# A change to a kernel

A Trainium2 kernel in raw Bass. Each change is traced through the code before it is run; then its result is given, and at the end why.

## The inputs

The reference program's inputs, by name, type and shape:

~~~text
L0_attn_x: float32 [1, 2048, 128]
L0_attn_W1: float32 [128, 512]
L0_attn_b1: float32 [512]
L0_attn_W2: float32 [128, 128]
L0_attn_b2: float32 [128]
L0_attn_gamma: float32 [128]
L0_attn_beta: float32 [128]
L0_ffn_w_gate: float32 [352, 128]
L0_ffn_w_up: float32 [352, 128]
L0_ffn_w_down: float32 [128, 352]
~~~

## The kernel

This version passes the check below.

~~~python
from contextlib import ExitStack
import concourse.bass as bass
from concourse import mybir
F32 = mybir.dt.float32
BF16 = mybir.dt.bfloat16
U32 = mybir.dt.uint32
ALU = mybir.AluOpType
ACT = mybir.ActivationFunctionType
AX_X = mybir.AxisListType.X
P = 128
EPS = 1e-5
BLOCK = 16
FP4_MAX = 6.0
SCALE_MIN = 1e-12
JUST_BELOW = 1.0 - 2.0 ** -22
UP = 2.0 ** 8
EXPONENT = 0x7F800000
MAGIC = (22 << 23) | 0x400000
MAGIC_MIN = 1.5 * 2.0 ** 22 * UP
Q_TERMS = (0, 0, 1, 1, 0, 2)
K_TERMS = (0, 1, 0, 1, 2, 0)
WIDTHS = (256,) * 6 + (128,) * 4
class Count:
    def __init__(self):
        self.n = 0
    def next(self):
        self.n += 1
        return self.n
def build(nc, x, W1, b1, W2, b2, gamma, beta, w_gate, w_up, w_down, out):
    _, S, D = x.shape
    FF = w_gate.shape[0]
    HD = 8
    CH = 512
    NCH = S // CH
    KT = S // P
    TPC = CH // P
    SLOTS = 8
    M = 4
    FEAT = 3
    PARTS = 5
    TERMS = len(Q_TERMS)
    RING = 3
    SB = 3
    LAG = 2
    WARM_UP = 6
    KEEP_WARM = {"xqT": 22, "gate": 2, "hqT": 17, "down": 1}
    FT = [(0, P), (P, P), (2 * P, FF - 2 * P)]
    NBF = FF // BLOCK
    NBD = D // BLOCK
    assert D == P and len(FT) == 3 and sum(WIDTHS) == S
    x_v = x[0].rearrange("(t p) d -> p t d", p=P)
    out_v = out[0].rearrange("(t p) d -> p t d", p=P)
    Q0 = [sum(WIDTHS[:c]) for c in range(len(WIDTHS))]
    STEPS = [(c, g, i) for c, w in enumerate(WIDTHS) for g in range(M * w // CH) for i in range(KT)]
    BEGIN = [STEPS.index((c, 0, 0)) for c in range(len(WIDTHS))] + [len(STEPS)]
    M_ORDER = (0, 2, 1, 3)
    def ms(c, g):
        per = CH // WIDTHS[c]
        return M_ORDER[g * per:(g + 1) * per]
    def group(c, g, a):
        some = ms(c, g)
        return [(m, b) for m in some[a * len(some) // 2:(a + 1) * len(some) // 2] for b in range(2)]
    AV = [6 + c % 2 for c in range(len(WIDTHS))]
    def spare_bank(at):
        return 13 - AV[STEPS[at - LAG][0]] if at >= LAG else 7
    PREP_AT = {2: ("k", 1280), 5: ("v", 2), 7: ("k", 1792), 9: ("v", 3), 11: ("u", 0), 13: ("q", 256),
               15: ("u", 1), 17: ("q", 512), 19: ("u", 2), 21: ("q", 1024), 23: ("u", 3), 25: ("q", 1536),
               27: ("w2", 0), 29: ("gate", 0), 31: ("up", 0), 33: ("down", 0)}
    TAIL = KT - 1
    WIDE, DENSE = KT - 6, KT - 2
    EVEN = {"y": 3, "xqT": 7, "gate": 9, "up": 11, "hqT": 15, "down": 17}
    ODD = {"y": 18, "xqT": 22, "gate": 24, "up": 26, "hqT": 30, "down": 31}
    TILE_AT = {t: (BEGIN[t // 2 + 1], ODD if t % 2 else EVEN) for t in range(WIDE)}
    for t in range(WIDE, DENSE):
        TILE_AT[t] = (BEGIN[WIDE // 2 + 1] + LAG + 12 * (t - WIDE),
                      {"y": 0, "xqT": 4, "gate": 5, "up": 7, "hqT": 10, "down": 11})
    TILE_AT[DENSE] = (BEGIN[-2] + LAG, {"y": 1, "xqT": 5, "gate": 6, "up": 8, "hqT": 12})
    JOB_AT = {at: (kind, i, None) for at, (kind, i) in PREP_AT.items()}
    for t, (base, offsets) in TILE_AT.items():
        JOB_AT |= {base + d: (kind, 0, t) for kind, d in offsets.items()}
    JOBS = [JOB_AT[at] for at in sorted(JOB_AT)]
    JOB_BANK = [spare_bank(at) for at in sorted(JOB_AT)]
    job_no = {job: k for k, job in enumerate(JOBS)}
    ACT_JOBS = [k for k, (kind, i, tile) in enumerate(JOBS)
                if kind in ("k", "q", "v", "u") or (kind == "gate" and tile is not None)]
    VEC_JOBS = [k for k in range(len(JOBS)) if k not in ACT_JOBS]
    def chunk_of(tile):
        return max(c for c in range(len(WIDTHS)) if Q0[c] <= tile * P)
    UNITS = [("k", 0, 256), ("q", 0, 256), ("k", 256, 512), ("k", 768, 512), ("k", 1280, 512), ("k", 1792, 256),
             ("q", 256, 256), ("q", 512, 512), ("q", 1024, 512), ("q", 1536, 512)]
    unit_no = {unit[:2]: n for n, unit in enumerate(UNITS)}
    with ExitStack() as ctx:
        def sb(name, shape, dt=F32):
            return ctx.enter_context(nc.sbuf_tensor(name, shape, dt))
        def sem(name):
            return ctx.enter_context(nc.semaphore(name))
        ps = ctx.enter_context(nc.psum_tensor("ps", [P, 8, CH], F32))
        ident = sb("ident", [P, P])
        mean_mat = sb("mean_mat", [P, P])
        ones_row = sb("ones_row", [1, P])
        minus_half = sb("minus_half", [P, 1])
        eps_col = sb("eps_col", [P, 1])
        zeros = sb("zeros", [P, CH], BF16)
        table_probe = sb("table_probe", [P, 1])
        x_sb = sb("x_sb", [P, KT, D])
        w1_sb = sb("w1_sb", [D, 4 * D])
        w1_qk = sb("w1_qk", [D, 2, D])
        b1_col = sb("b1_col", [P, 3])
        BV = 3 * 32
        b1v_rows = sb("b1v_rows", [BV, D])
        b1v_resid = sb("b1v_resid", [BV, D])
        b1v_parts = sb("b1v_parts", [BV, 3, D], BF16)
        ones_bf16 = sb("ones_bf16", [BV, P], BF16)
        w2_sb = sb("w2_sb", [D, D])
        b2_row = sb("b2_row", [1, D])
        gamma_col = sb("gamma_col", [P, 1])
        beta_col = sb("beta_col", [P, 1])
        beta_mat = sb("beta_mat", [P, P])
        w2_gamma = sb("w2_gamma", [D, D])
        w2_centred = sb("w2_centred", [D, D])
        y_bias = sb("y_bias", [P, D])
        wgate_n = sb("wgate_n", [P, 3, D])
        wup_n = sb("wup_n", [P, 3, D])
        wdown_n = sb("wdown_n", [P, FF])
        wgate_t = sb("wgate_t", [D, FF])
        wup_t = sb("wup_t", [D, FF])
        wdown_t = sb("wdown_t", [P, 3, D])
        xT = sb("xT", [D, S])
        feat = sb("feat", [P, FEAT, CH])
        parts = sb("parts", [P, PARTS, 3, CH], BF16)
        uT = sb("uT", [P, S])
        v_sb = sb("v_sb", [P, 2, TPC * D])
        v_pad = sb("v_pad", [P, KT, M, D])
        k_stack = sb("k_stack", [P, SLOTS, S], BF16)
        q_stack = sb("q_stack", [P, SLOTS, S], BF16)
        attn = sb("attn", [P, RING, 2, 2, CH])
        zu = sb("zu", [P, CH])
        class Rows:
            def __init__(self, buffers):
                (self.stats, self.mv, self.ve, self.rstd, self.amax, self.scale, self.rscale, self.x1p,
                 self.x1, self.xn, self.magic, self.gate, self.hqT, self.x2) = buffers
        shapes = {"stats": [P, 6], "mv": [P, 3, 2], "ve": [P, 1], "rstd": [P, 3], "amax": [P, NBF],
                  "scale": [P, NBF], "rscale": [P, NBF], "x1p": [P, D], "x1": [P, D],
                  "xn": [P, FF], "magic": [P, FF], "gate": [P, FF], "hqT": [P, 3, P], "x2": [P, D]}
        ROWS = [Rows([sb(f"{name}_{k}", shape) for name, shape in shapes.items()]) for k in "ab"]
        TAIL_ROWS = ROWS[TAIL % 2]
        xqT = sb("xqT", [D, 2, P])
        TAIL_Z, TAIL_Y, TAIL_XQT, TAIL_GATE, TAIL_UP, TAIL_DOWN = 6, 5, 6, 0, 1, 6
        TAIL_HQT, BEFORE_TAIL_DOWN = (4, 0, 5), 4
        x_loaded = [sem(f"x_loaded{n}") for n in range(5)]
        zeros_ready, ident_ready, consts_ready = sem("zeros_ready"), sem("ident_ready"), sem("consts_ready")
        b1_rows_loaded, b1_permuted, b1_made = sem("b1_rows_loaded"), sem("b1_permuted"), sem("b1_made")
        b1_ready = sem("b1_ready")
        b1v_loaded, b1v_ready = sem("b1v_loaded"), sem("b1v_ready")
        w1_kq_loaded, w1_uv_loaded, w1_k_ready = sem("w1_kq_loaded"), sem("w1_uv_loaded"), sem("w1_k_ready")
        w1_q_ready, w_loaded = sem("w1_q_ready"), sem("w_loaded")
        head_mm, head_act = sem("head_mm"), sem("head_act")
        split_done = sem("split_done")
        stack_zeroed, v_zeroed_early, v_zeroed, v_padded = (sem("stack_zeroed"), sem("v_zeroed_early"), sem("v_zeroed"),
                                                            sem("v_padded"))
        stacked = [sem(f"stacked{n}") for n in range(len(UNITS))]
        stacked_by_pool = [sem(f"stacked_by_pool{n}") for n in range(3)]
        scores_ready, attn_ready = sem("scores_ready"), sem("attn_ready")
        av_done, av_taken = sem("av_done"), sem("av_taken")
        job_made, job_by_act, job_by_vec = sem("job_made"), sem("job_by_act"), sem("job_by_vec")
        w2_ready, wq_ready = sem("w2_ready"), sem("wq_ready")
        vec_order, pool_order = sem("vec_order"), sem("pool_order")
        var_ready, rstd_ready = sem("var_ready"), sem("rstd_ready")
        xq_ready, hq_ready = sem("xq_ready"), sem("hq_ready")
        before_tail_down, tail_z, tail_y = sem("before_tail_down"), sem("tail_z"), sem("tail_y")
        tail_xqT, tail_xqT_copied = sem("tail_xqT"), sem("tail_xqT_copied")
        tail_gate, tail_silu, tail_up = sem("tail_gate"), sem("tail_silu"), sem("tail_up")
        tail_hqT, tail_hqT_by_act, tail_hqT_by_vec = sem("tail_hqT"), sem("tail_hqT_by_act"), sem("tail_hqT_by_vec")
        tail_x1, tail_down = sem("tail_x1"), sem("tail_down")
        x2_ready, out_written = sem("x2_ready"), [sem(f"out_written{k}") for k in "ab"]
        HEAD = [("xT", 0, 256, 0), ("k", 0, 256, 1), ("q", 0, 256, 2), ("xT", 256, 512, 3), ("xT", 768, 512, 4),
                ("k", 256, 512, 5), ("xT", 1280, 512, 7), ("xT", 1792, 256, 0), ("v", 0, 512, 6),
                ("k", 768, 512, 7), ("v", 512, 512, 6)]
        B1U_BANK = 2
        head_last = {job[3]: n for n, job in enumerate(HEAD)}
        head_no = {job[:2]: n for n, job in enumerate(HEAD)}
        X_LOADS = [(job[1], job[2]) for job in HEAD if job[0] == "xT"]
        xT_all = max(n for n, job in enumerate(HEAD) if job[0] == "xT") + 1
        W_LOADS = 9
        block = ctx.enter_context(nc.Block())
        b1_rows, b1_rows_by_feature = ROWS[1].gate[0:4, 0:D], ROWS[1].magic[0:4, 0:D]
        def zero_rows(eng, n):
            kind, start, w = UNITS[n]
            to = k_stack if kind == "k" else q_stack
            for t in range(TERMS, HD):
                eng.dma_start(to[t::8, :, start:start + w], zeros[:, 0:w]).then_inc(stacked[n], 16)
        def stack(eng, n, chosen=range(TERMS), by_pool=False):
            done = stacked_by_pool[n] if by_pool else stacked[n]
            kind, start, w = UNITS[n]
            to, terms = (k_stack, K_TERMS) if kind == "k" else (q_stack, Q_TERMS)
            for part in range(3):
                eng.wait_ge(split_done, 3 * n + part + 1)
                for t in (t for t in chosen if terms[t] == part):
                    eng.dma_start(to[t::8, :, start:start + w], parts[:, n % PARTS, part, 0:w]).then_inc(done, 16)
        SHARES = [((0, 1, 4), (2, 5, 3)), ((0, 2, 5), (1, 4, 3)), ((0, 1, 4), (2, 5, 3))]
        BY_DMA = [len(SHARES[0][0]), len(SHARES[1][0]), len(SHARES[2][0]) + HD - TERMS]
        def wait_stack(eng, n):
            if n < len(SHARES):
                eng.wait_ge(stacked[n], 16 * BY_DMA[n])
                eng.wait_ge(stacked_by_pool[n], 16 * len(SHARES[n][1]))
            else:
                eng.wait_ge(stacked[n], 16 * HD)
        def w1_by_feature(i):
            src = w1_sb[:, (2 + i) * D:(3 + i) * D].rearrange("k (h s d) -> k h d s", h=2, d=HD)
            return w1_qk[:, i, :].rearrange("k (h d s) -> k h d s", h=2, d=HD), src
        def load_x(sp, n):
            tiles = slice(X_LOADS[n][0] // P, (X_LOADS[n][0] + X_LOADS[n][1]) // P)
            sp.dma_start(x_sb[:, tiles, :], x_v[:, tiles, :]).then_inc(x_loaded[n], 16)
        @block.sync
        def _(sp):
            load_x(sp, 0)
            sp.dma_start(b1_rows, b1.rearrange("(a n) -> a n", a=4)).then_inc(b1_rows_loaded, 16)
            load_x(sp, 1)
            load_x(sp, 2)
            sp.wait_ge(zeros_ready, 1)
            for n in range(3, len(X_LOADS)):
                load_x(sp, n)
            zero_rows(sp, unit_no[("k", 256)])
            sp.wait_ge(stack_zeroed, 2)
            for n in range(3):
                stack(sp, n, SHARES[n][0])
            for start in (768, 1280, 1792):
                zero_rows(sp, unit_no[("k", start)])
                stack(sp, unit_no[("k", start)])
            for n in range(unit_no[("q", 256)], len(UNITS)):
                zero_rows(sp, n)
                stack(sp, n)
            for n in range(KT):
                sp.wait_ge(x2_ready, n + 1)
                sp.dma_start(out_v[:, n, :], ROWS[n % 2].x2[:, :]).then_inc(out_written[n % 2], 16)
            for k in range(2):
                sp.wait_ge(out_written[k], 16 * (KT // 2))
        @block.gpsimd
        def _(pool):
            order = Count()
            def link(ins):
                ins.then_inc(pool_order, 1)
                pool.wait_ge(pool_order, order.next())
            link(pool.memset(ident[:, :], 0.0))
            pool.affine_select(out=ident[:, :], in_=ident[:, :], compare_op=ALU.not_equal, fill=1.0,
                               base=0, pattern=[[-1, P]], channel_multiplier=1).then_inc(ident_ready, 1)
            pool.memset(v_pad[:, 0:TPC, :, :], 0.0).then_inc(v_zeroed_early, 1)
            pool.memset(ones_row[:, :], 1.0)
            pool.memset(mean_mat[:, :], 1.0 / D)
            pool.memset(minus_half[:, :], -0.5)
            pool.memset(eps_col[:, :], EPS)
            pool.memset(beta_mat[:, :], 1.0).then_inc(consts_ready, 1)
            pool.wait_ge(b1v_loaded, 3 * 16)
            link(pool.tensor_copy(b1v_parts[:, 0, :], b1v_rows[:, :]))
            link(pool.tensor_tensor(b1v_resid[:, :], b1v_rows[:, :], b1v_parts[:, 0, :], ALU.subtract))
            link(pool.tensor_copy(b1v_parts[:, 1, :], b1v_resid[:, :]))
            link(pool.tensor_tensor(b1v_parts[:, 2, :], b1v_resid[:, :], b1v_parts[:, 1, :], ALU.subtract))
            link(pool.tensor_copy(b1v_parts[32:33, 0, :], b1v_parts[32:33, 1, :]))
            pool.tensor_copy(b1v_parts[64:65, 0, :], b1v_parts[64:65, 2, :]).then_inc(b1v_ready, 1)
            pool.wait_ge(stack_zeroed, 2)
            for n in range(3):
                stack(pool, n, SHARES[n][1], by_pool=True)
            def pad_v(c):
                if c:
                    pool.wait_ge(v_zeroed, c)
                else:
                    pool.wait_ge(v_zeroed_early, 1)
                if ("v", c * CH) in head_no:
                    pool.wait_ge(head_act, head_no[("v", c * CH)] + 1)
                else:
                    pool.wait_ge(job_by_act, ACT_JOBS.index(job_no[("v", c, None)]) + 1)
                for m in range(M):
                    src = v_sb[:, c % 2, :].rearrange("p (t j n) -> p t j n", t=TPC, j=4)
                    to = v_pad[:, c * TPC:(c + 1) * TPC, m, :].rearrange("p t (j n) -> p t j n", j=4)
                    cols = slice(m * HD, (m + 1) * HD)
                    last = pool.tensor_copy(to[:, :, :, cols], src[:, :, :, cols])
                last.then_inc(v_padded, 1)
            pad_v(0)
            loads = [(w2_sb[:, :], W2), (gamma_col[:, :], gamma.rearrange("(p a) -> p a", a=1)),
                     (beta_col[:, :], beta.rearrange("(p a) -> p a", a=1)),
                     (b2_row[:, :], b2.rearrange("(a n) -> a n", a=1))]
            for to, w in ((wgate_n, w_gate), (wup_n, w_up)):
                loads += [(to[:, 0:2, :], w[0:2 * P, :].rearrange("(t p) d -> p t d", p=P)),
                          (to[0:FT[2][1], 2, :], w[2 * P:FF, :])]
            loads.append((wdown_n[:, :], w_down))
            assert len(loads) == W_LOADS
            with nc.allow_non_contiguous_dma(reason="gamma and beta onto partitions"):
                for to, frm in loads:
                    pool.dma_start(to, frm).then_inc(w_loaded, 16)
            pad_v(1)
            pad_v(2)
            pad_v(3)
            var_no = Count()
            def rstd(r, which):
                pool.wait_ge(var_ready, var_no.next())
                link(pool.tensor_tensor(r.ve[:, :], r.mv[:, which, 1:2], eps_col[:, :], ALU.add))
                pool.tensor_tensor(r.rstd[:, which:which + 1], r.ve[:, :], minus_half[:, :],
                                   ALU.pow).then_inc(rstd_ready, 1)
            for tile in range(TAIL - 1):
                for which in range(3):
                    rstd(ROWS[tile % 2], which)
            before = ROWS[(TAIL - 1) % 2]
            rstd(before, 0)
            rstd(before, 1)
            rstd(TAIL_ROWS, 0)
            rstd(before, 2)
            rstd(TAIL_ROWS, 1)
            rstd(TAIL_ROWS, 2)
        @block.tensor
        def _(pe):
            def mm(to, lhsT, rhs, start=True, stop=True):
                return pe.matmul(to, lhsT, rhs, start=start, stop=stop, skip_group_check=True)
            def columns(n, strips):
                step = 32 if strips else n
                return [slice(a, min(a + step, n)) for a in range(0, n, step)]
            def mm_rows(bank, a, lhsT, rhs, n, m=P, strips=True, **kw):
                for rows in columns(m, strips):
                    last = mm(ps[rows, bank, a:a + n], lhsT[:, rows], rhs, **kw)
                return last
            def turn(bank, a, src, n, m=P):
                return pe.transpose(ps[0:m, bank, a:a + n], src[:, 0:m], ident[0:n, 0:n])
            def turn_in_strips(bank, a, src):
                return mm_rows(bank, a, src, ident[:, :], P)
            def project(bank, kind, start, w, strips=True):
                weights = {"u": w1_sb[:, 0:D], "q": w1_qk[:, 0, :], "k": w1_qk[:, 1, :]}[kind]
                return mm_rows(bank, 0, weights, xT[:, start:start + w], w, strips=strips)
            def project_v(bank, c, strips=True):
                for i in range(TPC):
                    t = (c * TPC + i) * P
                    mm_rows(bank, i * P, xT[:, t:t + P], w1_sb[:, D:2 * D], P, strips=strips, start=(i == 0), stop=False)
                return mm_rows(bank, 0, ones_bf16, b1v_parts[:, 0:1, :].broadcast_to([BV, TPC, D]), CH, strips=strips,
                               start=False)
            pe.wait_ge(zeros_ready, 1)
            for _ in range(WARM_UP):
                mm(ps[:, 7, :], zeros[:, 0:P], zeros[:, :])
            pe.wait_ge(ident_ready, 1)
            before = {}
            for n, (kind, start, w, bank) in enumerate(HEAD):
                if bank in before:
                    pe.wait_ge(head_act, before[bank] + 1)
                before[bank] = n
                if kind == "xT":
                    pe.wait_ge(x_loaded[X_LOADS.index((start, w))], 16)
                    for i in range(w // P):
                        last = pe.transpose(ps[:, bank, i * P:(i + 1) * P], x_sb[:, start // P + i, :], ident[:, :])
                else:
                    pe.wait_ge(head_act, max(k for k, job in enumerate(HEAD)
                                             if job[0] == "xT" and job[1] < start + w) + 1)
                    if kind == "v":
                        pe.wait_ge(b1_ready, 1)
                        pe.wait_ge(b1v_ready, 1)
                        pe.wait_ge(w1_uv_loaded, 16)
                        last = project_v(bank, start // CH, strips=False)
                    else:
                        pe.wait_ge(w1_k_ready if kind == "k" else w1_q_ready, 1)
                        last = project(bank, kind, start, w, strips=False)
                last.then_inc(head_mm, 1)
                if n == 0:
                    pe.wait_ge(b1_permuted, 1)
                    mm(ps[:, 6, 1:3], b1_rows_by_feature, ident[0:4, 2:4]).then_inc(b1_made, 1)
                elif (kind, start) == ("k", 256):
                    mm(ps[:, B1U_BANK, 0:1], b1_rows, ident[0:4, 0:1]).then_inc(b1_made, 1)
            pe.wait_ge(head_act, xT_all)
            pe.wait_ge(b1_ready, 2)
            def wait_stacked(c, g, i):
                if c == g == 0 and ("k", i * P) in unit_no:
                    wait_stack(pe, unit_no[("k", i * P)])
                if g == i == 0 and ("q", Q0[c]) in unit_no:
                    wait_stack(pe, unit_no[("q", Q0[c])])
            def scores(at):
                c, g, i = STEPS[at]
                w = WIDTHS[c]
                wait_stacked(c, g, i)
                for a in range(2):
                    n = 2 * at + a
                    bank = 2 * (n % SB)
                    if n >= SB:
                        pe.wait_ge(attn_ready, n - SB + 1)
                    else:
                        pe.wait_ge(head_act, max(head_last[bank], head_last[bank + 1]) + 1)
                    for k, (m, b) in enumerate(group(c, g, a)):
                        for half in range(2):
                            rows = slice(64 * half, 64 * half + 64)
                            last = mm(ps[:, bank + half, k * w:(k + 1) * w],
                                      k_stack[rows, M * b + m, i * P:(i + 1) * P],
                                      q_stack[rows, M * b + m, Q0[c]:Q0[c] + w])
                    last.then_inc(scores_ready, 1)
            def times_v(at):
                c, g, i = STEPS[at]
                w = WIDTHS[c]
                if c == g == 0 and i % TPC == 0:
                    pe.wait_ge(v_padded, i // TPC + 1)
                if g == i == 0:
                    wait_spare(AV[c], at + LAG)
                for a in range(2):
                    pe.wait_ge(attn_ready, 2 * at + a + 1)
                    for k, (m, b) in enumerate(group(c, g, a)):
                        for half in range(2):
                            cols = slice(32 * (2 * half + b), 32 * (2 * half + b) + 32)
                            last = mm(ps[cols, AV[c], 0:w], v_pad[:, i, m, cols],
                                      attn[:, at % RING, a, half, k * w:(k + 1) * w],
                                      start=(m == M_ORDER[0] and i == 0), stop=(m == M_ORDER[-1] and i == KT - 1))
                last.then_inc(av_done, 1)
            def wait_job(k):
                if k in ACT_JOBS:
                    pe.wait_ge(job_by_act, ACT_JOBS.index(k) + 1)
                else:
                    pe.wait_ge(job_by_vec, VEC_JOBS.index(k) + 1)
            def wait_spare(bank, at):
                ks = [k for k, (a, b) in enumerate(zip(sorted(JOB_AT), JOB_BANK)) if b == bank and a < at]
                if ks:
                    wait_job(ks[-1])
                else:
                    pe.wait_ge(head_act, head_last[bank] + 1)
            def job(at):
                kind, i, tile = JOB_AT[at]
                k = job_no[(kind, i, tile)]
                bank = JOB_BANK[k]
                if k:
                    wait_job(k - 1)
                else:
                    pe.wait_ge(head_act, head_last[bank] + 1)
                if at >= BEGIN[1] + LAG:
                    pe.wait_ge(av_taken, STEPS[at - LAG][0])
                if tile is not None:
                    last = behind(kind, tile, bank)
                elif kind == "u":
                    last = project(bank, kind, i * CH, CH)
                elif kind in ("q", "k"):
                    last = project(bank, *UNITS[unit_no[(kind, i)]])
                elif kind == "v":
                    last = project_v(bank, i)
                elif kind == "w2":
                    pe.wait_ge(consts_ready, 1)
                    pe.wait_ge(w2_ready, 1)
                    mm_rows(bank, 0, mean_mat, w2_gamma[:, :], D)
                    mm_rows(bank, D, beta_mat, w2_sb[:, :], D, stop=False)
                    last = mm_rows(bank, D, ones_row, b2_row[:, :], D, start=False)
                elif kind == "down":
                    pe.wait_ge(wq_ready, 3)
                    for t, (f0, fn) in enumerate(FT):
                        last = turn(bank, t * P, wdown_n[:, f0:f0 + fn], P, fn)
                else:
                    pe.wait_ge(wq_ready, 1 if kind == "gate" else 2)
                    src = wgate_n if kind == "gate" else wup_n
                    for t, (f0, fn) in enumerate(FT):
                        last = turn(bank, f0, src[0:fn, t, :], fn)
                last.then_inc(job_made, 1)
            def y_of(tile, small, off):
                c = chunk_of(tile)
                z = zu[:, tile * P - Q0[c]:(tile + 1) * P - Q0[c]]
                turn_in_strips(small, off, z)
                return mm_rows(small, off + P, z, w2_centred[:, :], P)
            def hqT_of(r, bank):
                for t, (f0, fn) in enumerate(FT):
                    last = turn(bank, t * P, r.xn[:, f0:f0 + fn], P, fn)
                return last
            def down_of(r, small, off):
                for t, (f0, fn) in enumerate(FT):
                    last = mm_rows(small, off, r.hqT[0:fn, t, :], wdown_t[0:fn, t, :], D, start=(t == 0), stop=(t == 2))
                return last
            def behind(kind, tile, bank):
                r = ROWS[tile % 2]
                if kind == "y":
                    return y_of(tile, bank, 0)
                if kind == "xqT":
                    pe.wait_ge(xq_ready, tile + 1)
                    return turn_in_strips(bank, 0, r.xn[:, 0:D])
                if kind == "gate":
                    return mm_rows(bank, 0, xqT[:, tile % 2, :], wgate_t[:, :], FF)
                if kind == "up":
                    return mm_rows(bank, 0, xqT[:, tile % 2, :], wup_t[:, :], FF)
                if kind == "hqT":
                    pe.wait_ge(hq_ready, tile + 1)
                    return hqT_of(r, bank)
                return down_of(r, bank, 0)
            for at in range(len(STEPS)):
                scores(at)
                if at >= LAG:
                    times_v(at - LAG)
                if at in JOB_AT:
                    job(at)
            for at in range(len(STEPS) - LAG, len(STEPS)):
                times_v(at)
            def keep_warm(piece):
                for _ in range(KEEP_WARM.get(piece, 0)):
                    mm(ps[:, 2, :], zeros[:, 0:P], zeros[:, :])
            r = TAIL_ROWS
            wait_job(job_no[("hqT", 0, TAIL - 1)])
            down_of(ROWS[(TAIL - 1) % 2], BEFORE_TAIL_DOWN, 0).then_inc(before_tail_down, 1)
            pe.wait_ge(av_taken, len(WIDTHS))
            z = zu[:, TAIL * P - Q0[-1]:KT * P - Q0[-1]]
            turn_in_strips(TAIL_Z, 0, z).then_inc(tail_z, 1)
            mm_rows(TAIL_Y, 0, z, w2_centred[:, :], P).then_inc(tail_y, 1)
            keep_warm("xqT")
            pe.wait_ge(xq_ready, KT)
            pe.transpose(ps[:, TAIL_XQT, 0:P], r.xn[:, 0:D], ident[:, :]).then_inc(tail_xqT, 1)
            keep_warm("gate")
            pe.wait_ge(tail_xqT_copied, 1)
            mm_rows(TAIL_GATE, 0, xqT[:, TAIL % 2, :], wgate_t[:, :], FF).then_inc(tail_gate, 1)
            mm_rows(TAIL_UP, 0, xqT[:, TAIL % 2, :], wup_t[:, :], FF).then_inc(tail_up, 1)
            pe.wait_ge(tail_x1, 1)
            mm_rows(TAIL_DOWN, 0, ident, r.x1[:, :], D, stop=False)
            keep_warm("hqT")
            pe.wait_ge(hq_ready, KT)
            for t, (f0, fn) in enumerate(FT):
                turn(TAIL_HQT[t], 0, r.xn[:, f0:f0 + fn], P, fn).then_inc(tail_hqT, 1)
            keep_warm("down")
            for t, (f0, fn) in enumerate(FT):
                if t == 1:
                    pe.wait_ge(tail_hqT_by_vec, 1)
                else:
                    pe.wait_ge(tail_hqT_by_act, t // 2 + 1)
                last = mm_rows(TAIL_DOWN, 0, r.hqT[0:fn, t, :], wdown_t[0:fn, t, :], D, start=False, stop=(t == 2))
            last.then_inc(tail_down, 1)
        @block.scalar
        def _(act):
            def silu(to, frm, **kw):
                return act.activation(to, frm, ACT.Silu, **kw)
            act.dma_start(w1_sb[:, 2 * D:4 * D], W1[:, 2 * D:4 * D]).then_inc(w1_kq_loaded, 16)
            act.wait_ge(zeros_ready, 2)
            for part in range(3):
                act.dma_start(b1v_rows[32 * part:32 * part + 1, :],
                              b1[D:2 * D].rearrange("(a n) -> a n", a=1)).then_inc(b1v_loaded, 16)
            act.dma_start(w1_sb[:, 0:2 * D], W1[:, 0:2 * D]).then_inc(w1_uv_loaded, 16)
            silu(table_probe[:, :], zeros[:, 0:1])
            def project(kind, c, bank):
                if kind == "v":
                    if c >= 2:
                        act.wait_ge(v_padded, c - 1)
                    return silu(v_sb[:, c % 2, :], ps[:, bank, :])
                if kind == "u":
                    return silu(uT[:, c * CH:(c + 1) * CH], ps[:, bank, :], bias=b1_col[:, 0:1])
                n = unit_no[(kind, c)]
                w = UNITS[n][2]
                if n >= FEAT:
                    act.wait_ge(split_done, 3 * (n - FEAT + 1))
                return silu(feat[:, n % FEAT, 0:w], ps[:, bank, 0:w],
                            bias=b1_col[:, 1:2] if kind == "q" else b1_col[:, 2:3])
            for n, (kind, start, w, bank) in enumerate(HEAD):
                act.wait_ge(head_mm, n + 1)
                if kind == "xT":
                    last = act.activation(xT[:, start:start + w], ps[:, bank, 0:w], ACT.Copy)
                else:
                    if (kind, start) == ("k", 0):
                        act.wait_ge(b1_ready, 1)
                    last = project(kind, start // CH if kind == "v" else start, bank)
                last.then_inc(head_act, 1)
                if n == 0:
                    act.wait_ge(w1_kq_loaded, 16)
                    act.activation(*w1_by_feature(0), ACT.Copy).then_inc(w1_q_ready, 1)
            def job(at):
                kind, i, tile = JOB_AT[at]
                k = job_no[(kind, i, tile)]
                if k not in ACT_JOBS:
                    return
                act.wait_ge(job_made, k + 1)
                if (kind, i) == ("u", 0):
                    act.wait_ge(b1_ready, 2)
                if tile is None:
                    project(kind, i, JOB_BANK[k]).then_inc(job_by_act, 1)
                else:
                    silu(ROWS[tile % 2].gate[:, :], ps[:, JOB_BANK[k], 0:FF]).then_inc(job_by_act, 1)
            for at in range(len(STEPS)):
                for a in range(2):
                    n = 2 * at + a
                    act.wait_ge(scores_ready, n + 1)
                    if a == 0 and at >= RING:
                        act.wait_ge(av_done, at - RING + 1)
                    b = 2 * (n % SB)
                    silu(attn[:, at % RING, a, :, :], ps[:, b:b + 2, :]).then_inc(attn_ready, 1)
                    if a == 0 and at - 1 in JOB_AT:
                        job(at - 1)
            r = TAIL_ROWS
            act.wait_ge(tail_xqT, 1)
            act.activation(xqT[:, TAIL % 2, :], ps[:, TAIL_XQT, 0:P], ACT.Copy).then_inc(tail_xqT_copied, 1)
            act.wait_ge(tail_gate, 1)
            silu(r.gate[:, :], ps[:, TAIL_GATE, 0:FF]).then_inc(tail_silu, 1)
            for t in (0, 2):
                fn = FT[t][1]
                act.wait_ge(tail_hqT, t + 1)
                act.activation(r.hqT[0:fn, t, :], ps[0:fn, TAIL_HQT[t], 0:P], ACT.Copy).then_inc(tail_hqT_by_act, 1)
        @block.vector
        def _(dve):
            order = Count()
            rstd_no, variances = Count(), Count()
            def link(ins):
                ins.then_inc(vec_order, 1)
                dve.wait_ge(vec_order, order.next())
            def wait_made(kind, i, tile):
                k = job_no[(kind, i, tile)]
                dve.wait_ge(job_made, k + 1)
                return JOB_BANK[k]
            def wait_taken(kind, i, tile):
                dve.wait_ge(job_by_vec, VEC_JOBS.index(job_no[(kind, i, tile)]) + 1)
            def split(kind, start):
                n = unit_no[(kind, start)]
                w = UNITS[n][2]
                if (kind, start) in head_no:
                    dve.wait_ge(head_act, head_no[(kind, start)] + 1)
                else:
                    dve.wait_ge(job_by_act, ACT_JOBS.index(job_no[(kind, start, None)]) + 1)
                if n >= PARTS:
                    wait_stack(dve, n - PARTS)
                f, p = feat[:, n % FEAT, 0:w], parts[:, n % PARTS, :, 0:w]
                dve.tensor_copy(p[:, 0, :], f).then_inc(split_done, 1)
                dve.wait_ge(split_done, 3 * n + 1)
                link(dve.tensor_tensor(f, f, p[:, 0, :], ALU.subtract))
                dve.tensor_copy(p[:, 1, :], f).then_inc(split_done, 1)
                dve.wait_ge(split_done, 3 * n + 2)
                dve.tensor_tensor(p[:, 2, :], f, p[:, 1, :], ALU.subtract).then_inc(split_done, 1)
            class Blocks:
                def __init__(self, src, dst, nparts, nb, r):
                    def wide(t):
                        return t.unsqueeze(2).broadcast_to([nparts, nb, BLOCK])
                    self.src, self.dst = src, dst
                    self.amax, self.scale = r.amax[0:nparts, 0:nb], r.scale[0:nparts, 0:nb]
                    self.rscale = r.rscale[0:nparts, 0:nb]
                    self.wide_scale, self.wide_rscale = wide(self.scale), wide(self.rscale)
                    self.xn, self.magic = r.xn[0:nparts, 0:nb * BLOCK], r.magic[0:nparts, 0:nb * BLOCK]
                    self.xn_blocks = self.xn.rearrange("p (b k) -> p b k", k=BLOCK)
            def biggest(t):
                return dve.tensor_reduce(t.amax, t.src, AX_X, ALU.max, apply_absolute_value=True)
            def to_grid(t, factor, done):
                link(dve.reciprocal(t.rscale, t.scale))
                link(dve.scalar_tensor_tensor(out=t.xn_blocks, in0=t.src, scalar=factor, in1=t.wide_rscale,
                                              op0=ALU.mult, op1=ALU.mult))
                link(dve.tensor_scalar(t.magic.bitcast(U32), t.xn.bitcast(U32), EXPONENT, MAGIC,
                                       ALU.bitwise_and, ALU.bitwise_or))
                link(dve.scalar_tensor_tensor(out=t.xn, in0=t.magic, scalar=MAGIC_MIN, in1=t.xn,
                                              op0=ALU.max, op1=ALU.add))
                link(dve.scalar_tensor_tensor(out=t.xn, in0=t.magic, scalar=MAGIC_MIN, in1=t.xn,
                                              op0=ALU.max, op1=ALU.subtract))
                last = dve.scalar_tensor_tensor(out=t.dst, in0=t.xn_blocks, scalar=-1.0 / UP, in1=t.wide_scale,
                                                op0=ALU.mult, op1=ALU.mult)
                return last if done is None else last.then_inc(done, 1)
            def fp4(t, done=None):
                link(biggest(t))
                link(dve.tensor_scalar(t.scale, t.amax, 1.0 / FP4_MAX, SCALE_MIN, ALU.mult, ALU.max))
                return to_grid(t, JUST_BELOW * UP, done)
            def take_av(c):
                w = WIDTHS[c]
                dve.wait_ge(av_done, BEGIN[c + 1])
                for tile in range(TAIL):
                    if chunk_of(tile) == c - 1:
                        dve.wait_ge(job_made, job_no[("y", 0, tile)] + 1)
                dve.scalar_tensor_tensor(out=zu[:, 0:w], in0=ps[:, AV[c], 0:w], scalar=1.0 / S,
                                         in1=uT[:, Q0[c]:Q0[c] + w], op0=ALU.mult, op1=ALU.mult).then_inc(av_taken, 1)
            def statistics(src, which, r):
                dve.bn_stats(r.stats[:, :], src)
                dve.drain()
                dve.bn_aggr(r.mv[:, which, :], r.stats[:, :]).then_inc(var_ready, 1)
                variances.next()
            def wait_mean():
                dve.wait_ge(var_ready, variances.n)
            def normalise(src, to, which, r):
                return dve.tensor_scalar(to, src, r.mv[:, which, 0:1], r.rstd[:, which:which + 1],
                                         ALU.subtract, ALU.mult)
            def y_plus_x(r, y, tile):
                dve.wait_ge(rstd_ready, rstd_no.next())
                return dve.scalar_tensor_tensor(out=r.x1p[:, :], in0=y, scalar=r.rstd[:, 0:1],
                                                in1=x_sb[:, tile, :], op0=ALU.mult, op1=ALU.add)
            def quantised_x(r, x1_ready=None):
                centred = r.gate[:, 0:D]
                t = Blocks(centred.rearrange("p (b k) -> p b k", k=BLOCK),
                           r.xn[:, 0:D].rearrange("p (b k) -> p b k", k=BLOCK), P, NBD, r)
                wait_mean()
                link(dve.tensor_scalar(centred, r.x1p[:, :], r.mv[:, 1, 0:1], JUST_BELOW * UP, ALU.subtract, ALU.mult))
                link(biggest(t))
                link(dve.tensor_scalar(t.amax, t.amax, 1.0 / (FP4_MAX * JUST_BELOW * UP), None, ALU.mult))
                dve.wait_ge(rstd_ready, rstd_no.next())
                link(dve.tensor_scalar(t.scale, t.amax, r.rstd[:, 1:2], SCALE_MIN, ALU.mult, ALU.max))
                to_grid(t, r.rstd[:, 1:2], xq_ready)
                x1 = normalise(r.x1p[:, :], r.x1[:, :], 1, r)
                if x1_ready is None:
                    link(x1)
                else:
                    x1.then_inc(x1_ready, 1)
            def quantised_h(r):
                fp4(Blocks(r.gate[:, :].rearrange("p (b k) -> p b k", k=BLOCK),
                           r.xn[:, :].rearrange("p (b k) -> p b k", k=BLOCK), P, NBF, r), hq_ready)
            def finish(tile):
                r = ROWS[tile % 2]
                if tile >= 2:
                    dve.wait_ge(out_written[tile % 2], 16 * (tile // 2))
                normalise(r.x1p[:, :], r.x2[:, :], 2, r).then_inc(x2_ready, 1)
            def to_quantised_x(tile):
                r = ROWS[tile % 2]
                bank = wait_made("y", 0, tile)
                statistics(ps[:, bank, 0:P], 0, r)
                y_plus_x(r, ps[:, bank, P:2 * P], tile).then_inc(job_by_vec, 1)
                wait_taken("y", 0, tile)
                statistics(r.x1p[:, :], 1, r)
                quantised_x(r)
            def copy_xqT(tile):
                bank = wait_made("xqT", 0, tile)
                dve.tensor_copy(xqT[:, tile % 2, :], ps[:, bank, 0:P]).then_inc(job_by_vec, 1)
            def to_quantised_h(tile):
                r = ROWS[tile % 2]
                bank = wait_made("up", 0, tile)
                dve.wait_ge(job_by_act, ACT_JOBS.index(job_no[("gate", 0, tile)]) + 1)
                dve.tensor_tensor(r.gate[:, :], r.gate[:, :], ps[:, bank, 0:FF], ALU.mult).then_inc(job_by_vec, 1)
                wait_taken("up", 0, tile)
                quantised_h(r)
            def copy_hqT(tile):
                r = ROWS[tile % 2]
                fn = FT[2][1]
                bank = wait_made("hqT", 0, tile)
                dve.tensor_copy(r.hqT[:, 0:2, :].rearrange("p t n -> p (t n)"), ps[:, bank, 0:2 * P])
                dve.tensor_copy(r.hqT[0:fn, 2, :], ps[0:fn, bank, 2 * P:3 * P]).then_inc(job_by_vec, 1)
            def to_out(tile):
                r = ROWS[tile % 2]
                bank = wait_made("down", 0, tile)
                dve.tensor_tensor(r.x1p[:, :], ps[:, bank, 0:D], r.x1[:, :], ALU.add).then_inc(job_by_vec, 1)
                wait_taken("down", 0, tile)
                statistics(r.x1p[:, :], 2, r)
                dve.wait_ge(rstd_ready, rstd_no.next())
                finish(tile)
            dve.memset(zeros[:, :], 0.0).then_inc(zeros_ready, 1)
            dve.memset(b1v_rows[:, :], 0.0).then_inc(zeros_ready, 1)
            dve.memset(k_stack[:, :, 0:256], 0.0).then_inc(stack_zeroed, 1)
            dve.memset(q_stack[:, :, 0:256], 0.0).then_inc(stack_zeroed, 1)
            dve.memset(ones_bf16[:, :], 1.0)
            dve.wait_ge(b1_rows_loaded, 16)
            dve.tensor_copy(b1_rows_by_feature.rearrange("a (h d s) -> a h d s", h=2, d=HD),
                            b1_rows.rearrange("a (h s d) -> a h d s", h=2, d=HD)).then_inc(b1_permuted, 1)
            dve.wait_ge(w1_kq_loaded, 16)
            dve.tensor_copy(*w1_by_feature(1)).then_inc(w1_k_ready, 1)
            dve.wait_ge(b1_made, 1)
            dve.tensor_copy(b1_col[:, 1:3], ps[:, 6, 1:3]).then_inc(b1_ready, 1)
            def zero_v(c):
                dve.memset(v_pad[:, c * TPC:(c + 1) * TPC, :, :], 0.0).then_inc(v_zeroed, 1)
            split("k", 0)
            split("q", 0)
            dve.wait_ge(b1_made, 2)
            dve.tensor_copy(b1_col[:, 0:1], ps[:, B1U_BANK, 0:1]).then_inc(b1_ready, 1)
            split("k", 256)
            split("k", 768)
            zero_v(1)
            split("k", 1280)
            zero_v(2)
            def quantise_rows(w):
                blocks = w[:, 0:2, :].rearrange("p t (b k) -> p (t b) k", k=BLOCK)
                link(fp4(Blocks(blocks, blocks, P, 2 * NBD, ROWS[0])))
                fn = FT[2][1]
                blocks = w[0:fn, 2, :].rearrange("p (b k) -> p b k", k=BLOCK)
                fp4(Blocks(blocks, blocks, fn, NBD, ROWS[0]), wq_ready)
            split("k", 1792)
            zero_v(3)
            dve.wait_ge(w_loaded, 16 * W_LOADS)
            quantise_rows(wgate_n)
            split("q", 256)
            quantise_rows(wup_n)
            split("q", 512)
            dve.wait_ge(consts_ready, 1)
            dve.tensor_scalar(w2_gamma[:, :], w2_sb[:, :], gamma_col[:, 0:1], None, ALU.mult)
            dve.tensor_scalar(beta_mat[:, :], beta_mat[:, :], beta_col[:, 0:1], None, ALU.mult).then_inc(w2_ready, 1)
            blocks = wdown_n[:, :].rearrange("p (b k) -> p b k", k=BLOCK)
            fp4(Blocks(blocks, blocks, P, NBF, ROWS[0]), wq_ready)
            split("q", 1024)
            split("q", 1536)
            bank = wait_made("w2", 0, None)
            dve.tensor_tensor(w2_centred[:, :], w2_gamma[:, :], ps[:, bank, 0:D], ALU.subtract)
            dve.tensor_copy(y_bias[:, :], ps[:, bank, D:2 * D]).then_inc(job_by_vec, 1)
            wait_taken("w2", 0, None)
            dve.tensor_tensor(x_sb[:, :, :], x_sb[:, :, :], y_bias[:, :].unsqueeze(1).broadcast_to([P, KT, D]),
                              ALU.add)
            bank = wait_made("gate", 0, None)
            dve.tensor_copy(wgate_t[:, :], ps[:, bank, 0:FF]).then_inc(job_by_vec, 1)
            bank = wait_made("up", 0, None)
            dve.tensor_copy(wup_t[:, :], ps[:, bank, 0:FF]).then_inc(job_by_vec, 1)
            bank = wait_made("down", 0, None)
            dve.tensor_copy(wdown_t[:, 0:2, :].rearrange("p t n -> p (t n)"), ps[:, bank, 0:2 * P])
            fn = FT[2][1]
            dve.tensor_copy(wdown_t[0:fn, 2, :], ps[0:fn, bank, 2 * P:3 * P]).then_inc(job_by_vec, 1)
            for at in range(BEGIN[1], len(STEPS)):
                if at - LAG in BEGIN:
                    take_av(BEGIN.index(at - LAG) - 1)
                kind, _, tile = JOB_AT.get(at, (None, None, None))
                if tile is None:
                    continue
                if kind == "y":
                    to_quantised_x(tile)
                elif kind == "xqT":
                    copy_xqT(tile)
                elif kind == "up":
                    to_quantised_h(tile)
                elif kind == "hqT":
                    copy_hqT(tile)
                elif kind == "down":
                    to_out(tile)
            take_av(len(WIDTHS) - 1)
            r, before = TAIL_ROWS, ROWS[(TAIL - 1) % 2]
            dve.wait_ge(tail_z, 1)
            statistics(ps[:, TAIL_Z, 0:P], 0, r)
            dve.wait_ge(before_tail_down, 1)
            link(dve.tensor_tensor(before.x1p[:, :], ps[:, BEFORE_TAIL_DOWN, 0:D], before.x1[:, :], ALU.add))
            statistics(before.x1p[:, :], 2, before)
            dve.wait_ge(tail_y, 1)
            link(y_plus_x(r, ps[:, TAIL_Y, 0:P], TAIL))
            statistics(r.x1p[:, :], 1, r)
            rstd_before = rstd_no.next()
            quantised_x(r, tail_x1)
            dve.wait_ge(rstd_ready, rstd_before)
            finish(TAIL - 1)
            dve.wait_ge(tail_silu, 1)
            dve.wait_ge(tail_up, 1)
            link(dve.tensor_tensor(r.gate[:, :], r.gate[:, :], ps[:, TAIL_UP, 0:FF], ALU.mult))
            quantised_h(r)
            dve.wait_ge(tail_hqT, 2)
            dve.tensor_copy(r.hqT[:, 1, :], ps[:, TAIL_HQT[1], 0:P]).then_inc(tail_hqT_by_vec, 1)
            dve.wait_ge(tail_down, 1)
            statistics(ps[:, TAIL_DOWN, 0:D], 2, r)
            wait_mean()
            link(dve.tensor_scalar(r.x1p[:, :], ps[:, TAIL_DOWN, 0:D], r.mv[:, 2, 0:1], None, ALU.subtract))
            dve.wait_ge(out_written[TAIL % 2], 16 * (TAIL // 2))
            dve.wait_ge(rstd_ready, rstd_no.next())
            dve.tensor_scalar(r.x2[:, :], r.x1p[:, :], r.rstd[:, 2:3], None, ALU.mult).then_inc(x2_ready, 1)
_INS = ["L0_attn_x", "L0_attn_W1", "L0_attn_b1", "L0_attn_W2", "L0_attn_b2", "L0_attn_gamma", "L0_attn_beta",
        "L0_ffn_w_gate", "L0_ffn_w_up", "L0_ffn_w_down"]
def kernel(**inputs):
    import numpy as np
    import concourse.bacc as bacc
    from concourse.bass_utils import run_bass_kernel_spmd
    nc = bacc.Bacc("TRN2", target_bir_lowering=False, num_devices=1)
    arrays, args = {}, []
    for name in _INS:
        a = np.ascontiguousarray(inputs[name])
        arrays[f"in_{name}"] = a
        args.append(nc.dram_tensor(f"in_{name}", a.shape, mybir.dt.from_np(a.dtype), kind="ExternalInput").ap())
    shape = inputs["L0_attn_x"].shape
    out = nc.dram_tensor("out", shape, F32, kind="ExternalOutput").ap()
    build(nc, *args, out)
    r = run_bass_kernel_spmd(nc, [arrays], core_ids=[0])
    return r.results[0]["out"]
~~~

## The check

Each version is built for the chip and then run in the instruction-level simulator with its race detector on. The run must end, and the outputs must be finite and agree with the reference within bounds. A version can fail by a data race, a semaphore race, a deadlock, NaN or inf, wrong values, a read of memory that it has not written, or a refusal by the build. The simulator fills memory that was never written with NaN and refuses most reads of bytes that still belong to an earlier tile.

## Change 1, to the kernel above

~~~diff
--- before.py
+++ after.py
@@ -17,6 +17,11 @@
 EXPONENT = 0x7F800000
 MAGIC = (22 << 23) | 0x400000
 MAGIC_MIN = 1.5 * 2.0 ** 22 * UP
+LOG2_E = 1.4426950408889634
+ROUND = 1.5 * 2.0 ** 23 + 127
+Y_MAX, Y_MIN = 120.0, -125.0
+POWERS = (1.00000007, -0.69314697, 0.2402212, -0.05550713, 0.00967554, -0.00132765)
+LAST = POWERS[5]
 Q_TERMS = (0, 0, 1, 1, 0, 2)
 K_TERMS = (0, 1, 0, 1, 2, 0)
 WIDTHS = (256,) * 6 + (128,) * 4
@@ -71,6 +76,12 @@
     EVEN = {"y": 3, "xqT": 7, "gate": 9, "up": 11, "hqT": 15, "down": 17}
     ODD = {"y": 18, "xqT": 22, "gate": 24, "up": 26, "hqT": 30, "down": 31}
     TILE_AT = {t: (BEGIN[t // 2 + 1], ODD if t % 2 else EVEN) for t in range(WIDE)}
+    BY_VEC = range(WIDE - 1)
+    SLOW_EVEN = {"y": 3, "xqT": 7, "gate": 8, "up": 10, "hqT": 16, "down": 18}
+    SLOW_ODD = {"y": 19, "xqT": 23, "gate": 24, "up": 26, "hqT": 32, "down": 34}
+    ODD |= {"y": 19, "xqT": 23}
+    for t in BY_VEC:
+        TILE_AT[t] = (BEGIN[t // 2 + 1], SLOW_ODD if t % 2 else SLOW_EVEN)
     for t in range(WIDE, DENSE):
         TILE_AT[t] = (BEGIN[WIDE // 2 + 1] + LAG + 12 * (t - WIDE),
                       {"y": 0, "xqT": 4, "gate": 5, "up": 7, "hqT": 10, "down": 11})
@@ -82,7 +93,7 @@
     JOB_BANK = [spare_bank(at) for at in sorted(JOB_AT)]
     job_no = {job: k for k, job in enumerate(JOBS)}
     ACT_JOBS = [k for k, (kind, i, tile) in enumerate(JOBS)
-                if kind in ("k", "q", "v", "u") or (kind == "gate" and tile is not None)]
+                if kind in ("k", "q", "v", "u") or (kind == "gate" and tile is not None and tile not in BY_VEC)]
     VEC_JOBS = [k for k in range(len(JOBS)) if k not in ACT_JOBS]
     def chunk_of(tile):
         return max(c for c in range(len(WIDTHS)) if Q0[c] <= tile * P)
@@ -695,6 +706,34 @@
             def copy_xqT(tile):
                 bank = wait_made("xqT", 0, tile)
                 dve.tensor_copy(xqT[:, tile % 2, :], ps[:, bank, 0:P]).then_inc(job_by_vec, 1)
+            def activate_gate(tile):
+                r = ROWS[tile % 2]
+                y, n, f = r.gate[:, :], r.magic[:, :], r.xn[:, :]
+                spare = r.hqT[:, :, :].rearrange("p t n -> p (t n)")[:, 0:FF]
+                bank = wait_made("gate", 0, tile)
+                dve.tensor_scalar(y, ps[:, bank, 0:FF], -LOG2_E, Y_MAX, ALU.mult, ALU.min).then_inc(job_by_vec, 1)
+                wait_taken("gate", 0, tile)
+                link(dve.tensor_scalar(n, y, Y_MIN, None, ALU.max))
+                link(dve.tensor_scalar(spare, n, ROUND, None, ALU.add))
+                link(dve.scalar_tensor_tensor(out=f, in0=spare, scalar=ROUND, in1=n,
+                                              op0=ALU.subtract, op1=ALU.subtract))
+                link(dve.tensor_scalar(n.bitcast(U32), spare.bitcast(U32), 23, None, ALU.logical_shift_left))
+                link(dve.scalar_tensor_tensor(out=spare, in0=f, scalar=POWERS[4] / LAST, in1=f, op0=ALU.add, op1=ALU.mult))
+                for power in (3, 2, 1):
+                    link(dve.scalar_tensor_tensor(out=spare, in0=spare, scalar=POWERS[power] / LAST, in1=f,
+                                                  op0=ALU.add, op1=ALU.mult))
+                link(dve.scalar_tensor_tensor(out=spare, in0=spare, scalar=POWERS[0] / LAST, in1=n,
+                                              op0=ALU.add, op1=ALU.mult))
+                link(dve.tensor_scalar(spare, spare, LAST, 1.0, ALU.mult, ALU.add))
+                link(dve.reciprocal(f, spare))
+            def gated_h(tile):
+                r = ROWS[tile % 2]
+                bank = wait_made("up", 0, tile)
+                dve.scalar_tensor_tensor(out=r.gate[:, :], in0=r.gate[:, :], scalar=-1.0 / LOG2_E, in1=ps[:, bank, 0:FF],
+                                         op0=ALU.mult, op1=ALU.mult).then_inc(job_by_vec, 1)
+                wait_taken("up", 0, tile)
+                link(dve.tensor_tensor(r.gate[:, :], r.gate[:, :], r.xn[:, :], ALU.mult))
+                quantised_h(r)
             def to_quantised_h(tile):
                 r = ROWS[tile % 2]
                 bank = wait_made("up", 0, tile)
@@ -783,6 +822,10 @@
                     to_quantised_x(tile)
                 elif kind == "xqT":
                     copy_xqT(tile)
+                elif kind == "gate" and tile in BY_VEC:
+                    activate_gate(tile)
+                elif kind == "up" and tile in BY_VEC:
+                    gated_h(tile)
                 elif kind == "up":
                     to_quantised_h(tile)
                 elif kind == "hqT":
~~~

### Trace

1. The diff in order.
 - Hunk 1 adds the constants `LOG2_E`, `ROUND`, `Y_MAX`, `Y_MIN`, `POWERS` and `LAST`.
 - Hunk 2 adds `BY_VEC`, `SLOW_EVEN` and `SLOW_ODD`, updates `ODD`, and rewrites `TILE_AT` for tiles 0 to 8. Step numbers and spare banks 6/7 move.
 - Hunk 3 drops the gates of `BY_VEC` tiles from `ACT_JOBS`, so they enter `VEC_JOBS`.
 - Hunk 4 adds `activate_gate` and `gated_h` on VectorE. They touch `gate`, `magic`, `xn`, `hqT`, one PSUM bank, `job_by_vec`, `vec_order`.
 - Hunk 5 dispatches them in the VectorE loop.

2. Do the new step numbers collide, which would silently drop a job from the dict `JOB_AT`? S is 2048 from `sum(WIDTHS)`, so KT = 16, WIDE = 10, DENSE = 14. `BEGIN` is 0, 32, 64, 96, 128, 160, 192, 208, 224, 240, 256.
 - Tile 0 (base 32) has 35, 39, 40, 42, 48, 50. Tile 1 has 51, 55, 56, 58, 64, 66. Tile 2 starts at 67. The last prep job is at 33.
 - Tile 7 (base 128) ends at 160 and 162; tile 8 (base 160) has 163, 167, 168, 170, 176, 178.
 - Tile 9 holds a reference to the `ODD` dict, and `|=` on a dict updates it in place. Its steps are 179, 183, 184, 186, 190, 191. Tile 10 starts at 194.
 All steps are distinct, and each tile's jobs finish before the next tile's `y`.

3. Can `down` of an odd tile, now at base+2 of the next chunk, deadlock against `take_av`? At step 66, VectorE runs `take_av(1)` first, which waits `av_done` >= 64. `times_v(63)` is issued by TensorE at step 65, so that wait can be met. TensorE's job at 66 waits `av_taken` >= `STEPS[64][0]` = 2, which `take_av(1)` supplies as its second increment. `take_av(1)` also waits for the `y` jobs of tiles whose chunk is 0, tiles 0 and 1 at steps 35 and 51, long issued. No cycle.

4. Does `hqT` at step 64 collide in PSUM with the next chunk's accumulator? `spare_bank(64)` uses `STEPS[62][0]` = 1, so AV is 7 and the spare is 6. `AV[2]` is also 6, and `times_v(64)` starts there at step 66. It first calls `wait_spare(6, 66)`, whose last bank-6 job is `hqT` of tile 1; its `wait_job` needs VectorE's `copy_hqT(1)`, which stands at 64 in VectorE order, before `take_av(1)`. The bank is therefore drained first and the wait can be met. `down` at 66 uses bank 7, released by the `av_taken` wait of step 3. The same pattern repeats at 96, 128 and 160.

5. Do the counters still agree? `VEC_JOBS` is ordered by step, and VectorE walks steps in order with one `job_by_vec` increment for each of y, xqT, gate, up, hqT, down. `activate_gate` increments once, on its PSUM read; `gated_h` once. TensorE's next job calls `wait_job(k - 1)`, which now picks `job_by_vec` for these gates. ScalarE's `job` returns early when `k not in ACT_JOBS`, and `ACT_JOBS.index` is used on both sides for tiles 9 to 14. `to_quantised_h`, which waits on `job_by_act`, is reached only for tiles outside `BY_VEC`. The counters match. `job_made` still rises once per job.

6. Who last used each scratch buffer in `activate_gate`?
 - `xn`: TensorE read `xn[:, 0:D]` for the xqT transpose. VectorE's `copy_xqT` waited on that job's `job_made`, so the read is over.
 - `hqT`: TensorE's `down_of(tile - 2)` read it. `to_out(tile - 2)` waited `job_made`; by step 2 it precedes this tile's gate.
 - `gate`: `quantised_x` used columns 0:D as `centred`, with linked readers.
 - `magic`: VectorE only, with linked readers; the early b1 use on `ROWS[1]` ended in the head.
 `spare` is the 384 columns of `hqT` flattened and cut to FF; FF is at most 384 because FT's third tile fits 128 partitions. Every byte is written before being read.

7. Is each VectorE read-after-write ordered? The Trainium skill's Vector engine page warns that the pipeline drain does not make a same-engine read safe without a semaphore. The write of `y` increments `job_by_vec` and `wait_taken("gate", 0, tile)` follows before `n` reads it. Every later op in `activate_gate`, including the last `reciprocal`, is linked. In `gated_h`, the product into `gate` is followed by `wait_taken("up", 0, tile)`, and the next product is linked before `quantised_h`. The overwrite of `n` follows the linked reader of old `n`. No gap remains.

8. Does anything overwrite `xn` or `gate` between `activate_gate` and `gated_h`? For tile 0 the steps are 40 and 42, for tile 1 56 and 58; no other job or `take_av` lies between. ScalarE no longer writes these gates.

9. Are operands legal? The PSUM operand is the only PSUM input in both instructions that read one, satisfying the PSUM page's limit of one for VectorE. Both PSUM reads are fp32. The logical shift has uint32 on both sides; the scalar-operand page says raw-bit logical shifts are exact on the 32-bit lane.

10. Is the arithmetic right? `ROUND` = 12582912 + 127, an exact fp32 integer. Adding n puts 127 + k in the low bits of `spare`. Shifting left by 23 discards the higher fixed bits, giving 2^k for k from -125 to 120, fields 2 to 247. `f` = k - n, so 2^n = 2^k * 2^(-f); the coefficients 1, -0.693, 0.2402, ... are those of 2^(-f). The four Horner products give f^5 + ... + (P1/L)f; adding P0/L, multiplying by 2^k and LAST, and adding 1 gives 1 + exp(-g). The reciprocal is the sigmoid. `y * (-1/LOG2_E)` restores g, and the product with `up` and `xn` is silu(g)*up.

11. Can an intermediate overflow? `POWERS[0] / LAST` is about -753, or 2^9.6, so at y = 120 the product with 2^120 passes 2^128 before LAST scales it back. That needs g below about -82. The gate comes from a normalised, FP4-quantised row times `wgate`; a value that extreme is implausible, but the input data are not printed. Ordinary gates stay far away. A difference near 1e-7 from the table's silu can only flip rare FP4 roundings.

12. Do other streams notice? GpSimd's `rstd` order stays tile by tile, since step 2 keeps tiles sequential, and the tail reads `job_no` by name. No buffer is added.

13. Forecast: no certain fault appears. The riskiest new access is `spare` in `hqT`, closed by `to_out(tile - 2)` waiting on `job_made` for `down`. Residual doubt lies in FP4 flips and the overflow corner; the forecast is a pass.

Verdict before the run: it passes the check (chance of passing: 86 in 100).

### Result

The version passed the check. It also gave the right result on a Trainium2 chip.

## Why change 1 passed

A near version failed with a data race:

~~~text
RaceCondition: Single-core race (core 0)
WRITE(rstd_b) without proper synchronization with prior op READ(rstd_b) which is DVE instruction #706, but this WRITE is only synchronized with DVE instructions through #705.
[cut]
~~~

From that version to this one:

~~~diff
--- before.py
+++ after.py
@@ -80,4 +80,5 @@
     SLOW_EVEN = {"y": 3, "xqT": 7, "gate": 8, "up": 10, "hqT": 16, "down": 18}
     SLOW_ODD = {"y": 19, "xqT": 23, "gate": 24, "up": 26, "hqT": 32, "down": 34}
+    ODD |= {"y": 19, "xqT": 23}
     for t in BY_VEC:
         TILE_AT[t] = (BEGIN[t // 2 + 1], SLOW_ODD if t % 2 else SLOW_EVEN)
~~~

The schedule is the dict `JOB_AT`, filled tile by tile by `JOB_AT |= {base + d: (kind, 0, t) ...}`, so two jobs on one step lose the earlier one silently. Tile 8 has base 160 and `SLOW_EVEN`, which puts its `down` at 178. Tile 9 has the same base but uses `ODD`. `ODD |= {"y": 19, "xqT": 23}` puts its `y` at 179. Tile 9's entry in `TILE_AT` holds that same dict object, so the update reaches it.

The near version lacks only this line. Tile 9's `y` is then also at 178 and replaces tile 8's `down`. `to_out(8)` never runs, so VectorE makes one `var_ready` increment fewer and takes one `rstd_no` fewer. GpSimd still runs three `rstd` calls for tile 8, so each later call answers the following statistic.

In the tail, `statistics(before.x1p[:, :], 2, before)` then releases `rstd(TAIL_ROWS, 0)`, which writes `rstd_b`. The next VectorE instruction, `y_plus_x(r, ...)`, reads `rstd_b` after a wait that an earlier GpSimd write already meets. These are likely #705 and #706, as the message names a write ordered only through #705. In the passing version, `tail_z`'s statistic releases that write and the read waits for it.

The trace in hindsight. The forecast was right. Step 2 decided it: tile 8 ends at 178 and tile 9 starts at 179, which recounts correctly, as does the remark that `|=` updates the dict in place. Step 13 ranked the `hqT` scratch as the riskiest access, while the near version's run points at the one-step gap that step 2 had checked. Step 11 rested on a guess about the unprinted inputs: the pass settles that the overflow corner and the rounding flips of quantised values do no harm for the inputs tested. The chip result agrees.

To carry over. When a change shifts entries of a schedule kept in a dict keyed by step number, compute every key, including those of unchanged entries that share a base, since a collision silently drops a job and shifts every semaphore count that the job fed.
